# A change to a kernel

A Trainium2 kernel in Tile for eight cores. Each change is traced through the code before it is run; then its result is given, and at the end why.

## The inputs

From the reference program:

~~~python
kernel_name = 'mk_seq_postln_d1_jaxref_r8_39c0b5'
~~~

The reference program's inputs, by name, type and shape, before any split over the cores:

~~~text
L0_attn_x: bfloat16 [1, 2048, 128]
L0_attn_W_dq: bfloat16 [64, 128]
L0_attn_W_uq: bfloat16 [128, 64]
L0_attn_W_dkv: bfloat16 [64, 128]
L0_attn_W_uk: bfloat16 [128, 64]
L0_attn_W_uv: bfloat16 [128, 64]
L0_attn_W_o: bfloat16 [128, 128]
L0_ffn_w_router: bfloat16 [128, 8]
L0_ffn_wi: bfloat16 [8, 128, 512]
L0_ffn_wo: bfloat16 [8, 512, 128]
~~~

## The kernel

This version passes the check below.

~~~python
from concourse import mybir
import concourse.bass as bass
F32 = mybir.dt.float32
BF = mybir.dt.bfloat16
F16 = mybir.dt.float16
I32 = mybir.dt.int32
U32 = mybir.dt.uint32
ALU = mybir.AluOpType
AF = mybir.ActivationFunctionType
AX = mybir.AxisListType
ET = mybir.EngineType
RG = [list(range(8))]
SCALE = 8.0 ** -0.5
EPS = 1e-5
CAP = 80.0
HEAD = 155.0
TOP = 212.0
SAFE = 1e-30
def input_shard_spec():
    return {"L0_attn_W_o": (("core_a", "core_b", "hbm"), None)}
def exchange(tc, o, i, **k):
    with tc.collective(replica_groups=RG, shared_outs=[o], sems=1) as cc:
        (r,) = cc.sems
        inc = cc.remote_dma_broadcast_einops(o, i, remote_sem=r, **k)
        cc.wait_inc(r, inc, acquire=[o])
def kernel(tc, ins, outs):
    nc = tc.nc
    with tc.sbuf_pool(name="const", bufs=1) as cp, tc.sbuf_pool(name="work", bufs=1) as wp, \
            tc.psum_pool(name="ps", bufs=1) as ps:
        with tc.manual_schedule(engines={ET.PE, ET.Activation}):
            body(tc, nc, ins, outs[0], cp, wp, ps)
def body(tc, nc, ins, out, cp, wp, ps):
    x = ins["L0_attn_x"]
    V_, A_, T_, G_ = nc.vector, nc.scalar, nc.tensor, nc.gpsimd
    def sb(shape, dt, name):
        return cp.tile(shape, dt, name=name)
    def tmp(shape, dt, name, bufs=2):
        return wp.tile(shape, dt, name=name, tag=name, bufs=bufs)
    cnt = [2]
    def bank(i):
        return ps.tile([128, 512], F32, name=f"bank{i}", tag=f"bank{i}", bufs=1, offset=2048 * i)
    def pair():
        i = cnt[0] % 3
        cnt[0] += 1
        return i
    def stile():
        i = pair()
        return ps.tile([128, 2, 512], F32, name=f"pair{i}", tag=f"pair{i}", bufs=1, offset=4096 * i)
    def stwo():
        i = pair()
        return bank(2 * i), bank(2 * i + 1)
    def mtile():
        return bank(7)
    iop = sb([128, 1], I32, "iop")
    ioc = sb([128, 128], F32, "ioc")
    wuq = sb([128, 64], BF, "wuq")
    wuk = sb([128, 64], BF, "wuk")
    wuv = sb([128, 64], BF, "wuv")
    wdq = sb([64, 128], BF, "wdq")
    wdkv = sb([64, 128], BF, "wdkv")
    wo_s = sb([16, 128], BF, "wo_s")
    xt = sb([128, 2, 8, 128], BF, "xt")
    warm = sb([128, 128], BF, "warm")
    A_.preload_act_table_set("natural_log_exp_and_others")
    nc.sync.dma_start(out=wuq[:], in_=ins["L0_attn_W_uq"][:, :])
    nc.sync.dma_start(out=wuk[:], in_=ins["L0_attn_W_uk"][:, :])
    nc.sync.dma_start(out=wdq[:], in_=ins["L0_attn_W_dq"][:, :])
    nc.sync.dma_start(out=wdkv[:], in_=ins["L0_attn_W_dkv"][:, :])
    for hf in range(2):
        nc.sync.dma_start(out=xt[:, hf], in_=x[0, 1024 * hf:1024 * hf + 1024, :].rearrange("(p j) c -> p j c", j=8))
    V_.memset(warm[:], 0.5)
    G_.iota(iop[:], [[0, 1]], base=0, channel_multiplier=1)
    G_.iota(ioc[:], [[1, 128]], base=0, channel_multiplier=0, allow_small_or_imprecise_dtypes=True)
    G_.dma_start(out=wo_s[:], in_=ins["L0_attn_W_o"][:, :])
    G_.dma_start(out=wuv[:], in_=ins["L0_attn_W_uv"][:, :])
    pid_v = V_.partition_id()
    pid_g = G_.partition_id()
    pid_s = nc.sync.partition_id()
    iopf = sb([128, 1], F32, "iopf")
    V_.tensor_copy(iopf[:], iop[:])
    idf = sb([128, 128], F32, "idf")
    V_.tensor_scalar(idf[:], ioc[:], iopf[:, 0:1], None, ALU.is_equal)
    idb = sb([128, 128], BF, "idb")
    V_.tensor_copy(idb[:], idf[:])
    PH = sb([128, 4, 32], F16, "PH")
    PL = sb([128, 4, 32], F16, "PL")
    G_.memset(PH[:], 0.0)
    G_.memset(PL[:], 0.0)
    wdqs = sb([64, 16], F32, "wdqs")
    G_.tensor_copy(wdqs[:], wdq[:, bass.ds(pid_g * 16, 16)])
    wdkv32 = sb([64, 128], F32, "wdkv32")
    G_.tensor_copy(wdkv32[:], wdkv[:])
    CP = sb([128, 4, 4, 128], F16, "CP")
    G_.memset(CP[:, 1], 0.0)
    V = sb([128, 16, 2, 9], F32, "V")
    G_.memset(V[:, :, :, 8:9], 1.0)
    qmi = sb([128, 1], I32, "qmi")
    V_.tensor_single_scalar(qmi[:], iop[:], 31, ALU.bitwise_and)
    qm = sb([128, 1], F32, "qm")
    V_.tensor_copy(qm[:], qmi[:])
    row0 = sb([128, 1], F32, "row0")
    t0 = sb([128, 1], F32, "t0")
    t1 = sb([128, 1], F32, "t1")
    mnk = sb([128, 1], F32, "mnk")
    mnq = sb([128, 1], F32, "mnq")
    idh = sb([128, 128], F16, "idh")
    hkm = sb([128, 2, 128], F16, "hkm")
    hm = sb([128, 2], F32, "hm")
    hbi = sb([128, 1], I32, "hbi")
    hb = sb([128, 1], F32, "hb")
    WSC = bank(6)
    def keep_warm(n, cols=512, dst=None):
        for _ in range(n):
            T_.matmul((WSC if dst is None else dst)[:, 0:cols], warm[:],
                      warm[:].unsqueeze(1).to_broadcast([128, cols // 128, 128]), start=True, stop=True)
    keep_warm(5)
    keep_warm(1, 128)
    m = mtile()
    T_.matmul(m[0:64, 0:128], wuq[:], idb[:], start=True, stop=True)
    T_.matmul(m[0:64, 128:192], wuq[:], wuk[:], start=True, stop=True)
    keep_warm(2)
    U = sb([64, 64], F32, "U")
    V_.tensor_copy(U[:], m[0:64, 128:192])
    uqs = sb([64, 16], BF, "uqs")
    V_.tensor_copy(uqs[:], m[0:64, bass.ds(pid_v * 16, 16)])
    V_.tensor_single_scalar(row0[:], qm[:], 0.0, ALU.is_equal)
    V_.tensor_single_scalar(t0[:], qm[:], 9.0, ALU.is_ge)
    V_.tensor_single_scalar(t1[:], qm[:], 17.0, ALU.is_ge)
    V_.tensor_single_scalar(hbi[:], iop[:], 5, ALU.logical_shift_right)
    V_.tensor_single_scalar(mnq[:], t1[:], -1.0, ALU.mult)
    V_.tensor_sub(mnk[:], t1[:], t0[:])
    V_.tensor_copy(hb[:], hbi[:])
    w = mtile()
    T_.matmul(w[0:64, 64:80], U[:], wdqs[:], start=True, stop=True)
    T_.matmul(w[:, 0:16], wdq[:], uqs[:], start=True, stop=True)
    keep_warm(1)
    kv = sb([64, 16], F32, "kv")
    V_.tensor_copy(kv[:], w[0:64, 64:80])
    V_.tensor_add(mnk[:], mnk[:], row0[:])
    for h in range(2):
        V_.tensor_single_scalar(hm[:, h:h + 1], hb[:], float(h), ALU.is_equal)
    V_.tensor_copy(idh[:], idf[:])
    T_.matmul(w[:, 16:32], wdkv32[:], kv[:], start=True, stop=True)
    w4 = w[:, 0:32].rearrange("p (g d) -> p g d", g=4).unsqueeze(2).to_broadcast([128, 4, 3, 8])
    PH4 = PH[:, :, 1:25].rearrange("p g (a d) -> p g a d", a=3)
    PL4 = PL[:, :, 1:25].rearrange("p g (a d) -> p g a d", a=3)
    V_.tensor_copy(PH4, w4)
    V_.tensor_tensor(PL4, w4, PH4, ALU.subtract)
    xT = sb([128, 2048], BF, "xT")
    def transpose_x(g, dst):
        hf, lo = g // 2, 64 * (g % 2)
        sv = dst.rearrange("c (p j) -> c j p", j=8)
        for j in range(8):
            T_.matmul(sv[:, j, :], xt[lo:lo + 64, hf, j, :], idb[lo:lo + 64, lo:lo + 64], start=True, stop=True)
    QA = sb([128, 2048], F16, "QA")
    KA = sb([128, 2048], F16, "KA")
    WT = {0: PH, 1: PL}
    def project(dst, qk, G):
        cols = slice(512 * G, 512 * G + 512)
        for n in range(2):
            for par in range(2):
                T_.matmul(dst[64 * par:64 * par + 64, :],
                          WT[n][:, 2 * qk:2 * qk + 2, :].rearrange("p h c -> p (h c)"), xT[:, cols],
                          start=n == 0, stop=n == 1)
    kxs = []
    def norm_a(blocks, nv):
        for n_, blk in enumerate(blocks):
            T_.matmul(nv[:, 32 * n_:32 * n_ + 32], xT[:, 128 * blk:128 * blk + 128], PH[:, :, 1:9],
                      start=True, stop=True)
    def norm_b(sq, nb):
        n2 = sb([128, 4, nb], F32, f"n2{len(kxs)}")
        V_.reduce_sum(n2[:].rearrange("p g b -> p b g"), sq[:].rearrange("p (b g d) -> p b g d", b=nb, g=4), axis=AX.X)
        return n2
    def norm_c(n2, nb, nv):
        T_.matmul(nv[0:2 * nb, 384:512], n2[:, 2:4, :].rearrange("p h b -> p (h b)"), idf[:], start=True, stop=True)
        km = tmp([24, 1], F32, "km")
        V_.reduce_max(km[0:2 * nb], nv[0:2 * nb, 384:512], axis=AX.X)
        return km
    def norm_d(km, nb, nv):
        T_.matmul(nv[:, 0:2 * nb], km[0:2 * nb, 0:1].to_broadcast([2 * nb, 128]), idf[0:2 * nb, 0:2 * nb],
                  start=True, stop=True)
        kx = sb([128, 2], F32, f"kx{len(kxs)}")
        V_.reduce_max(kx[:], nv[:, 0:2 * nb].rearrange("p (h b) -> p h b", h=2), axis=AX.X)
        if kxs:
            V_.tensor_tensor(kx[:], kx[:], kxs[-1][:], ALU.max)
        kxs.append(kx)
    def norm_e(n2, nb):
        b9 = tmp([128, 12, 2], F32, "b9")
        V_.scalar_tensor_tensor(b9[:, 0:nb], n2[:, 0:2, :].rearrange("p h b -> p b h"), 9.05,
                                kxs[-1][:].unsqueeze(1).to_broadcast([128, nb, 2]), ALU.mult, ALU.mult)
        bi = tmp([128, 12, 2], I32, "bi")
        V_.tensor_single_scalar(bi[:, 0:nb], b9[:, 0:nb].bitcast(I32), 1, ALU.logical_shift_right)
        bs = sb([128, nb, 2], I32, f"bs{len(kxs)}")
        V_.tensor_single_scalar(bs[:], bi[:, 0:nb], 0x1FC00000, ALU.add)
        return bs
    def sample(G, hq, dst):
        for i in range(1 if G == 0 else 0, 4):
            T_.matmul(dst[:, 128 * i:128 * i + 128], hq[:, 128 * i:128 * i + 128], hkm[:, :, 0:64],
                      start=True, stop=True)
    def sample0(hq, dst):
        T_.matmul(dst[:, 0:256], hq[:, 0:128], hkm[:].rearrange("p h k -> p (h k)"), start=True, stop=True)
        for h in range(2):
            T_.matmul(dst[:, 128 * h:128 * h + 128], idb[:], negm[:], start=False, stop=True, skip_group_check=True)
    def ref_max(cm, dst, i0):
        V_.reduce_max(cm[:, i0:4].rearrange("p i h -> p (i h)"),
                      dst[:, 128 * i0:512].rearrange("p (i h k) -> p (i h) k", i=4 - i0, h=2), axis=AX.X)
    def ref_place(G, cm, bs, b0):
        i0 = 1 if G == 0 else 0
        cr = tmp([128, 4, 2], F32, "cr")
        V_.scalar_tensor_tensor(cr[:, i0:4], bs[:].bitcast(F32)[:, b0 + i0:b0 + 4, :], -3 * (TOP + HEAD), cm[:, i0:4],
                                ALU.add, ALU.max)
        if i0:
            V_.tensor_copy(cr[:, 0, :], cm[:, 0, :])
        V_.tensor_scalar(CP[:, G].rearrange("p i (a h z) -> p i a h z", a=2, h=2)[:, :, :, :, 0],
                         cr[:].unsqueeze(2).to_broadcast([128, 4, 2, 2]), -1.0 / 3, -HEAD, ALU.mult, ALU.add)
    def place_ref(G, dst):
        for i in range(4):
            T_.matmul(dst[:, 128 * i:128 * i + 128], CP[:, G, i, :], idh[:], start=False, stop=True,
                      skip_group_check=True)
    def low(dst, hi, mn, src):
        V_.scalar_tensor_tensor(dst, hi, mn[:, 0:1], src, ALU.mult, ALU.add)
    def hik(dst, src, act):
        if act:
            A_.activation(dst, src, AF.Identity, bias=row0[:, 0:1])
        else:
            V_.tensor_scalar(dst, src, row0[:, 0:1], None, ALU.add)
    def hiq(dst, src, act):
        if act:
            A_.activation(dst, src, AF.Copy)
        else:
            V_.tensor_copy(dst, src)
    def qc(G):
        return slice(512 * G, 512 * G + 512)
    WVh = sb([128, 16], F16, "WVh")
    WVl = sb([128, 16], F16, "WVl")
    woT = sb([128, 16], BF, "woT")
    kvv = sb([64, 16], F32, "kvv")
    def value_weights_a(m):
        T_.matmul(m[:, 0:16], wo_s[:], idb[0:16, 0:16], start=True, stop=True)
        A_.activation(woT[:], m[:, 0:16], AF.Copy)
    def value_weights_b(m):
        T_.matmul(m[0:64, 16:32], wuv[:], woT[:], start=True, stop=True)
        A_.activation(kvv[:], m[0:64, 16:32], AF.Copy)
    def value_weights_c(m):
        T_.matmul(m[:, 32:48], wdkv32[:], kvv[:], start=True, stop=True)
        A_.activation(WVh[:], m[:, 32:48], AF.Copy)
        V_.tensor_tensor(WVl[:], m[:, 32:48], WVh[:], ALU.subtract)
    negm = sb([128, 128], BF, "negm")
    negT = sb([128, 128], BF, "negT")
    hk0 = sb([128, 512], F16, "hk0")
    hk1 = sb([128, 512], F16, "hk1")
    hq0 = sb([128, 512], F16, "hq0")
    hq1 = sb([128, 512], F16, "hq1")
    bk0, bq1, bx0, bx1, bx2, bx3 = bank(0), bank(1), bank(2), bank(3), bank(4), bank(5)
    nv = WSC
    transpose_x(0, bx0[:])
    A_.activation(xT[:, 0:512], bx0[:], AF.Copy)
    transpose_x(1, bx1[:])
    V_.tensor_copy(xT[:, 512:1024], bx1[:])
    bw = mtile()
    value_weights_a(bw)
    project(bk0[:], 1, 0)
    for h in range(2):
        A_.activation(hkm[:, h, :], bk0[:, 0:128], AF.Copy, scale=hm[:, h:h + 1])
    value_weights_b(bw)
    project(bq1[:], 0, 1)
    hiq(hq1[:], bq1[:], False)
    norm_a(range(8), nv)
    sq = sb([128, 256], F32, "sq8a")
    A_.activation(sq[:], nv[:, 0:256], AF.Square)
    n2 = norm_b(sq, 8)
    value_weights_c(bw)
    hik(hk0[:], bk0[:], True)
    ms = bank(3)
    sample(1, hq1, ms[:])
    km = norm_c(n2, 8, nv)
    cm1 = tmp([128, 4, 2], F32, "cm")
    ref_max(cm1, ms, 0)
    bk1 = bank(2)
    project(bk1[:], 1, 1)
    norm_d(km, 8, nv)
    bs = norm_e(n2, 8)
    ref_place(1, cm1, bs, 4)
    bq0 = WSC
    project(bq0[:], 0, 0)
    hiq(hq0[:], bq0[:], True)
    transpose_x(2, bx2[:])
    transpose_x(3, bx3[:])
    A_.activation(xT[:, 1024:1536], bx2[:], AF.Copy)
    A_.activation(xT[:, 1536:2048], bx3[:], AF.Copy)
    low(KA[:, qc(0)], hk0[:], mnk, bk0[:])
    hik(hk1[:], bk1[:], True)
    place_ref(1, bq1[:])
    low(QA[:, qc(1)], hq1[:], mnq, bq1[:])
    sel = sb([128, 18], F32, "sel")
    mT = sb([128, 128], F32, "mT")
    W15 = sb([128, 15, 128], BF, "W15")
    Wp = sb([128, 8, 128], BF, "Wp")
    onesb = sb([128, 128], BF, "onesb")
    epst = sb([128, 1], F32, "epst")
    wr = sb([128, 8], BF, "wr")
    wr32 = sb([128, 8], F32, "wr32")
    wrc = sb([128, 8], F32, "wrc")
    cen = sb([128, 128], F32, "cen")
    xo = sb([128, 2, 128], BF, "xo")
    wi = sb([128, 8, 512], BF, "wi")
    wo = sb([128, 8, 4, 128], BF, "wo")
    nc.sync.dma_start(out=xo[:], in_=x[0, :, :].rearrange("(T p r) c -> p T r c", T=2, r=8)[:, :, bass.ds(pid_s, 1), :])
    nc.sync.dma_start(out=wr[:], in_=ins["L0_ffn_w_router"][:, :])
    for hh in range(2):
        nc.sync.dma_start(out=wi[:, 4 * hh:4 * hh + 4, :],
                          in_=ins["L0_ffn_wi"][4 * hh:4 * hh + 4].rearrange("e h f -> h e f"))
        nc.sync.dma_start(out=wo[:, 4 * hh:4 * hh + 4, :, :],
                          in_=ins["L0_ffn_wo"][4 * hh:4 * hh + 4].rearrange("e (p f) h -> p e f h", f=4))
    G_.memset(CP[:, 0], 0.0)
    G_.tensor_scalar(negm[:], ioc[:], iopf[:, 0:1], -1e30, ALU.is_gt, ALU.mult)
    G_.tensor_scalar(negT[:], ioc[:], iopf[:, 0:1], -1e30, ALU.is_lt, ALU.mult)
    G_.tensor_scalar(mT[:], ioc[:], iopf[:, 0:1], None, ALU.is_ge)
    G_.memset(CP[:, 2:4], 0.0)
    G_.memset(epst[:], EPS)
    strict = sb([128, 128], BF, "strict")
    G_.tensor_scalar(strict[:], ioc[:], iopf[:, 0:1], None, ALU.is_gt)
    G_.tensor_copy(W15[:, 0:8, :], strict[:].unsqueeze(1).to_broadcast([128, 8, 128]))
    incl = sb([128, 128], BF, "incl")
    G_.tensor_copy(incl[:], mT[:])
    G_.tensor_copy(W15[:, 8:15, :], incl[:].unsqueeze(1).to_broadcast([128, 7, 128]))
    G_.tensor_copy(Wp[:].rearrange("p s q -> p (s q)"),
                   W15[:].rearrange("p s q -> p (s q)")[:, bass.ds(pid_g * 128, 1024)])
    G_.memset(onesb[:], 1.0)
    G_.tensor_copy(wr32[:], wr[:])
    G_.tensor_single_scalar(cen[:], idf[:], 1.0 / 128, ALU.subtract)
    tgt = sb([128, 1], F32, "tgt")
    def consts():
        V_.tensor_scalar(hbi[:], iop[:], 5, 1, ALU.logical_shift_right, ALU.bitwise_and)
        V_.tensor_copy(hb[:], hbi[:])
        V_.scalar_tensor_tensor(tgt[:], hb[:], 9.0, qm[:], ALU.mult, ALU.add)
        V_.scalar_tensor_tensor(tgt[:], t0[:], -100.0, tgt[:], ALU.mult, ALU.add)
        V_.tensor_scalar(sel[:], ioc[:, 0:18], tgt[:, 0:1], None, ALU.is_equal)
    def router_const():
        m = mtile()
        T_.matmul(m[:, 0:8], cen[:], wr32[:], start=True, stop=True)
        V_.tensor_copy(wrc[:], m[:, 0:8])
    def values(b0, nb, m=None):
        m = mtile() if m is None else m
        for n_ in range(nb):
            blk = b0 + n_
            for n, W_ in enumerate((WVh, WVl)):
                T_.matmul(m[:, 16 * n_:16 * n_ + 16], xT[:, 128 * blk:128 * blk + 128], W_[:], start=n == 0, stop=n == 1)
        V_.tensor_copy(V[:, b0:b0 + nb, :, 0:8], m[:, 0:16 * nb].rearrange("p (b h d) -> p b h d", b=nb, h=2))
    st = {}
    def late_q(G):
        m = mtile()
        project(m[:], 0, G)
        q32 = tmp([128, 512], F32, "q32")
        V_.tensor_copy(q32[:], m[:])
        hq_ = tmp([128, 512], F16, "hql")
        G_.tensor_copy(hq_[:], q32[:])
        G_.tensor_tensor(QA[:, qc(G)], hq_[:], mnq[:, 0:1].to_broadcast([128, 512]), ALU.mult)
        qp = sb([128, 512], F16, f"qp{G}")
        G_.tensor_tensor(qp[:], QA[:, qc(G)], q32[:], ALU.add)
        st["hq%d" % G], st["qp%d" % G] = hq_, qp
    def late_place(G):
        m = mtile()
        for i in range(4):
            T_.matmul(m[:, 128 * i:128 * i + 128], CP[:, G, i, :], idh[:], start=True, stop=True)
        V_.tensor_tensor(QA[:, qc(G)], m[:], st["qp%d" % G][:], ALU.add)
    def late_k(G):
        m = mtile()
        hk_ = tmp([128, 512], F16, "hkl", 1)
        project(m[:], 1, G)
        hik(hk_[:], m[:], False)
        low(KA[:, qc(G)], hk_[:], mnk, m[:])
    def late_sample(G, b0):
        cm = tmp([128, 4, 2], F32, "cm")
        m = mtile()
        sample(G, st["hq%d" % G], m[:])
        ref_max(cm, m, 0)
        ref_place(G, cm, st["bs8"], b0)
    def group0_a():
        cm = tmp([128, 4, 2], F32, "cm")
        m, m0 = mtile(), bank(3)
        sample(0, hq0, m[:])
        sample0(hq0, m0)
        ref_max(cm, m, 1)
        V_.reduce_max(cm[:, 0, :], m0[:, 0:256].rearrange("p (h k) -> p h k", h=2), axis=AX.X)
        ref_place(0, cm, bs, 0)
        low(KA[:, qc(1)], hk1[:], mnk, bk1[:])
    def group0_b():
        place_ref(0, bq0[:])
        low(QA[:, qc(0)], hq0[:], mnq, bq0[:])
    def norm8_a():
        m = mtile()
        norm_a(range(8, 16), m[:])
        nqk = tmp([128, 256], F32, "nqk")
        V_.tensor_copy(nqk[:], m[:, 0:256])
        sq = sb([128, 256], F32, "sq8b")
        V_.tensor_tensor(sq[:], nqk[:], nqk[:], ALU.mult)
        st["sq8"] = sq
    def norm8_c():
        st["n8"] = norm_b(st["sq8"], 8)
        st["km"] = norm_c(st["n8"], 8, mtile())
    def norm8_d():
        norm_d(st["km"], 8, mtile())
        st["bs8"] = norm_e(st["n8"], 8)
    st["yt"] = WSC
    def units(G):
        full = [[[(j, 0, 512, 0)], [(j + 1, 0, 512, 0)]] for j in range(0, 4 * G, 2)]
        return full + [[[(4 * G, 0, 512, 0)], [(4 * G + 1, 128, 384, 0)]],
                       [[(4 * G + 2, 256, 256, 0), (4 * G + 3, 384, 128, 256)]]]
    def scores(G, unit, exact=False):
        ts = [stile() for _ in unit]
        for t, tile_ in zip(ts, unit):
            for (j, off, wdt, col) in tile_:
                for h in range(2):
                    r = 32 * (2 * (j % 2) * (len(tile_) == 1) + h)
                    T_.matmul(t[:, h, col:col + wdt], KA[r:r + 32, 128 * j:128 * j + 128],
                              QA[r:r + 32, 512 * G + off:512 * G + off + wdt], start=True, stop=True)
                if (j == 0 and G == 0) or (exact and j >= 4 * G):
                    for h in range(2):
                        T_.matmul(t[:, h, col:col + 128], idb[:], negT[:], start=False, stop=True, skip_group_check=True)
        Ps = []
        for t, tile_ in zip(ts, unit):
            wtot = sum(c[2] for c in tile_)
            P = tmp([128, 2, 512], F32, "P", 9)
            A_.activation(P[:, :, 0:wtot], t[:, :, 0:wtot], AF.Exp, scale=SCALE)
            Ps.append(P)
        return Ps
    def mask(G, unit, Ps):
        for P, tile_ in zip(Ps, unit):
            for (j, off, wdt, col) in tile_:
                if j >= 4 * G and j > 0:
                    G_.tensor_tensor(P[:, :, col:col + 128], P[:, :, col:col + 128],
                                     mT[:].unsqueeze(1).to_broadcast([128, 2, 128]), ALU.mult)
    def pv(G, unit, Ps):
        yt = st["yt"]
        for P, tile_ in zip(Ps, unit):
            for (j, off, wdt, col) in tile_:
                for h in range(2):
                    r = 32 * (2 * (j % 2) + h)
                    T_.matmul(yt[r:r + 9, off:off + wdt], V[:, j, h, :], P[:, h, col:col + wdt],
                              start=j < 2, stop=j >= 4 * G + 2)
    Y = sb([128, 2, 8, 16], F32, "Y")
    def finish_a(G, last):
        ysb = tmp([128, 512], F32, "ysb")
        yt = st["yt"]
        if last:
            A_.activation(ysb[:], yt[:], AF.Copy)
        else:
            V_.tensor_copy(ysb[:], yt[:])
        if G == 1:
            V_.memset(yt[64:128, 0:128], 0.0)
        st["ysb"] = ysb
    okc = sb([128, 2], F32, "okc")
    def finish_b(G, exact=False):
        b = G % 2
        ysb = st["ysb"]
        m = mtile()
        mv = m[:, 0:144].rearrange("p (s c) -> p s c", s=8)
        yv = ysb[:].rearrange("p (t s) -> p s t", s=8)
        for a in range(2):
            for S in range(8):
                p0 = 64 * b + 32 * a
                T_.matmul(mv[p0:p0 + 32, S, :], yv[:, S, 32 * a:32 * a + 32], sel[:], start=True, stop=True)
        rng = slice(64 * b, 64 * b + 64)
        mvh = mv[rng].rearrange("p s (h c) -> p s h c", h=2)
        rec = tmp([128, 8, 2], F32, "rec")
        V_.reciprocal(rec[rng], mvh[:, :, :, 8])
        yn = tmp([128, 8, 16], F32, "yn")
        V_.tensor_tensor(yn[rng].rearrange("p s (h d) -> p s h d", h=2), mvh[:, :, :, 0:8],
                         rec[rng].unsqueeze(3).to_broadcast([64, 8, 2, 8]), ALU.mult)
        exchange(tc, Y[rng, G // 2], yn[rng], rearrange="R p S c -> S p R c")
        if not exact:
            ok = tmp([128, 8, 2], F32, "ok")
            V_.tensor_single_scalar(ok[rng], mvh[:, :, :, 8], SAFE, ALU.is_ge)
            V_.tensor_reduce(okc[rng, G // 2:G // 2 + 1], ok[rng].rearrange("p s h -> p (s h)"), axis=AX.X, op=ALU.min)
    def ln_stats(z, name):
        s6 = tmp([128, 6], F32, name + "s")
        V_.bn_stats(s6[:], z)
        mv = tmp([128, 2], F32, name + "m")
        V_.bn_aggr(mv[:], s6[:])
        lnv = tmp([128, 1], F32, name + "l")
        A_.activation(lnv[:], mv[:, 1:2], AF.Ln, bias=epst[:, 0:1])
        r = tmp([128, 1], F32, name + "r")
        A_.activation(r[:], lnv[:], AF.Exp, scale=-0.5)
        return mv, r
    def ln_apply(dst, z, mv, r):
        V_.tensor_scalar(dst, z, mv[:, 0:1], r[:, 0:1], ALU.subtract, ALU.mult)
    x1 = sb([128, 2, 128], F32, "x1")
    OUT = sb([128, 2, 128], BF, "OUT")
    ALLO = sb([128, 2, 8, 128], BF, "ALLO")
    mo = [dict(), dict()]
    def moe_z(T):
        z = tmp([128, 128], F32, "z")
        zs = tmp([128, 1], F32, "zs")
        V_.scalar_tensor_tensor(z[:], Y[:, T].rearrange("p r c -> p (r c)"), 1.0, xo[:, T, :], ALU.mult, ALU.add,
                                accum_out=zs[:])
        m = bank((7, 0)[T])
        T_.matmul(m[:, 0:128], z[:], idf[:], start=True, stop=True)
        mo[T].update(z=z, zm=m, zs=zs)
    def moe_zc(T):
        z, zs = mo[T]["z"], mo[T]["zs"]
        nm = tmp([128, 1], F32, "nm")
        V_.tensor_single_scalar(nm[:], zs[:], -1.0 / 128, ALU.mult)
        zc = tmp([128, 128], F32, "zc")
        V_.tensor_scalar(zc[:], z[:], nm[:, 0:1], None, ALU.add)
        zT = tmp([128, 128], F32, "zT")
        V_.tensor_copy(zT[:], mo[T]["zm"][:, 0:128])
        m = bank((7, 2)[T])
        T_.matmul(m[:, 0:128], zc[:], idf[:], start=True, stop=True)
        xTb = tmp([128, 128], BF, "xTb")
        if T == 1:
            A_.activation(xTb[:], m[:, 0:128], AF.Copy)
        else:
            V_.tensor_copy(xTb[:], m[:, 0:128])
        mo[T].update(zc=zc, zT=zT, xTb=xTb)
    def moe_logits(T):
        m = bank((7, 1)[T])
        T_.matmul(m[:, 0:8], mo[T]["zT"][:], wrc[:], start=True, stop=True)
        lg = m
        mx = tmp([128, 8], F32, "mx")
        ix = tmp([128, 8], U32, "ix")
        V_.max_with_indices(mx[:], ix[:], lg[:, 0:8])
        mk17 = tmp([128, 17], BF, "mk")
        mk = mk17[:, 0:16].rearrange("p (k e) -> p k e", k=2)
        V_.tensor_tensor(mk17[:, 16:17], okc[:, 0:1], okc[:, T:T + 1], ALU.mult)
        V_.tensor_tensor(mk, ioc[:, 0:8].unsqueeze(1).to_broadcast([128, 2, 8]),
                         ix[:, 0:2].unsqueeze(2).to_broadcast([128, 2, 8]), ALU.is_equal)
        MA = tmp([128, 8, 17], BF, "MA")
        exchange(tc, MA[:], mk17[:], repeat="R p c -> S p R c")
        mo[T].update(MA=MA, mk=mk, mx=mx)
        mo[T]["lnm"], mo[T]["lnr"] = ln_stats(mo[T]["zc"][:], "ln1")
        ln_apply(x1[:, T, :], mo[T]["zc"][:], mo[T]["lnm"], mo[T]["lnr"])
    def moe_gates(T):
        mx, mk, r = mo[T]["mx"], mo[T]["mk"], mo[T]["lnr"]
        nmx = tmp([128, 1], F32, "nmx")
        V_.tensor_scalar(nmx[:], mx[:, 0:1], r[:, 0:1], -1.0, ALU.mult, ALU.mult)
        ex = tmp([128, 8], F32, "ex")
        sm = tmp([128, 1], F32, "sm")
        A_.activation(ex[:], mx[:], AF.Exp, bias=nmx[:, 0:1], scale=r[:, 0:1], accum_out=sm[:])
        rs = tmp([128, 1], F32, "rs")
        V_.reciprocal(rs[:], sm[:])
        gt = tmp([128, 2], F32, "gt")
        V_.tensor_scalar(gt[:], ex[:, 0:2], rs[:, 0:1], r[:, 0:1], ALU.mult, ALU.mult)
        gm = tmp([128, 2, 8], F32, "gm")
        V_.tensor_tensor(gm[:], mk, gt[:].unsqueeze(2).to_broadcast([128, 2, 8]), ALU.mult)
        mo[T]["gm"] = gm
    bad = sb([1, 1], I32, "bad")
    def moe_pos(T):
        MA, gm = mo[T]["MA"], mo[T]["gm"]
        pos = mtile()
        for k in range(8):
            T_.matmul(pos[:, 0:16], Wp[:, k, :], MA[:, 7 - k, 0:16], start=k == 0, stop=False)
        for k in range(8):
            T_.matmul(pos[:, 8:16], onesb[:], MA[:, k, 0:8], start=False, stop=k == 7)
        if T == 1:
            for k in range(8):
                T_.matmul(pos[0:1, 16:17], onesb[:, 0:1], MA[:, k, 16:17], start=k == 0, stop=k == 7)
        cb2 = tmp([128, 16], F32, "cb2")
        V_.scalar_tensor_tensor(cb2[:], pos[:, 0:16], CAP, gm[:].rearrange("p k e -> p (k e)"), ALU.is_lt, ALU.mult)
        cb = tmp([128, 8], F32, "cb")
        V_.tensor_add(cb[:], cb2[:, 0:8], cb2[:, 8:16])
        mo[T]["cb"] = cb
        if T == 1:
            V_.tensor_scalar(bad[:], pos[0:1, 16:17], -1.0, 1024.0, ALU.mult, ALU.add)
    def ffn_in(T, e, hp, act):
        for f in range(4):
            T_.matmul(hp[:, 128 * f:128 * f + 128], wi[:, e, f::4], mo[T]["xTb"][:], start=True, stop=True)
        hT = tmp([128, 512], BF, "hT%d" % T, 6)
        if act:
            A_.activation(hT[:], hp, AF.Relu)
        else:
            V_.tensor_relu(hT[:], hp)
        mo[T]["h%d" % e] = hT
    def ffn_out(T, e, o):
        hT = mo[T]["h%d" % e]
        for f in range(4):
            T_.matmul(o, hT[:, 128 * f:128 * f + 128], wo[:, e, f, :], start=f == 0, stop=f == 3)
    def combine(T, e, o):
        if e == 0:
            mo[T]["acc"] = tmp([128, 128], F32, "acc")
        acc = mo[T]["acc"]
        V_.scalar_tensor_tensor(acc[:], o, mo[T]["cb"][:, e:e + 1], x1[:, T, :] if e == 0 else acc[:], ALU.mult, ALU.add)
    def moe_end(T):
        acc = mo[T]["acc"]
        mv, r = ln_stats(acc[:], "ln2")
        ln_apply(OUT[:, T, :], acc[:], mv, r)
        exchange(tc, ALLO[:, T], OUT[:, T, :], repeat="R p c -> S p R c")
        nc.sync.dma_start(out=out[0, 1024 * T:1024 * T + 1024, :].rearrange("(p r) c -> p (r c)", r=8),
                          in_=ALLO[:, T].rearrange("p r c -> p (r c)"))
    def ffn0_in(e):
        m = mtile()
        ffn_in(0, e, m[:], False)
    def ffn0_out(*es):
        m = mtile()
        for n_, e in enumerate(es):
            ffn_out(0, e, m[:, 128 * n_:128 * n_ + 128])
        for n_, e in enumerate(es):
            combine(0, e, m[:, 128 * n_:128 * n_ + 128])
    def ffn_all(T):
        Oa, Ob = bank(4), bank(5)
        def o1(e):
            return (Oa if e < 4 else Ob)[:, 128 * (e % 4):128 * (e % 4) + 128]
        ffn_in(T, 0, bank(3)[:], True)
        moe_logits(T)
        ffn_in(T, 1, bank(0)[:], True)
        ffn_in(T, 2, bank(2)[:], True)
        ffn_in(T, 3, bank(1)[:], False)
        moe_gates(T)
        ffn_out(T, 0, o1(0))
        ffn_out(T, 1, o1(1))
        ffn_in(T, 4, bank(3)[:], True)
        ffn_in(T, 5, bank(0)[:], False)
        ffn_out(T, 2, o1(2))
        ffn_out(T, 3, o1(3))
        ffn_in(T, 6, bank(2)[:], True)
        ffn_in(T, 7, bank(1)[:], True)
        ffn_out(T, 4, o1(4))
        ffn_out(T, 5, o1(5))
        moe_pos(T)
        ffn_out(T, 6, o1(6))
        ffn_out(T, 7, o1(7))
        cb = mo[T]["cb"]
        tt = tmp([128, 3, 128], F32, "tt", 1)
        for e in range(3):
            A_.activation(tt[:, e, :], o1(e), AF.Copy, scale=cb[:, e:e + 1])
        G_.tensor_tensor(tt[:, 0, :], tt[:, 0, :], tt[:, 1, :], ALU.add)
        G_.tensor_tensor(tt[:, 0, :], tt[:, 0, :], tt[:, 2, :], ALU.add)
        acc = tmp([128, 128], F32, "acc")
        V_.scalar_tensor_tensor(acc[:], o1(3), cb[:, 3:4], x1[:, T, :], ALU.mult, ALU.add)
        for e in range(4, 7):
            V_.scalar_tensor_tensor(acc[:], o1(e), cb[:, e:e + 1], acc[:], ALU.mult, ALU.add)
        V_.tensor_tensor(acc[:], acc[:], tt[:, 0, :], ALU.add)
        V_.scalar_tensor_tensor(acc[:], o1(7), cb[:, 7:8], acc[:], ALU.mult, ALU.add)
        mo[T]["acc"] = acc
    def L(f, *a):
        return lambda: f(*a)
    steps = [(G, u) for G in (1, 0, 2, 3) for u in units(G)]
    def warm0(n):
        return lambda: keep_warm(n, dst=WSC)
    fills = {
        0: ([group0_a], [L(values, 0, 8)]),
        1: ([group0_b], [L(late_q, 2)]),
        2: ([], [norm8_a]),
        3: ([consts], [norm8_c]),
        4: ([norm8_d], [L(late_sample, 2, 0)]),
        5: ([L(late_place, 2)], []),
        6: ([L(finish_b, 1)], [L(late_k, 2)]),
        7: ([router_const], [L(values, 8, 8)]),
        8: ([L(finish_b, 0)], [L(late_q, 3)]),
        9: ([], [L(moe_z, 0)]),
        10: ([L(moe_zc, 0)], [L(late_sample, 3, 4)]),
        11: ([L(late_place, 3)], [L(late_k, 3)]),
        12: ([L(moe_logits, 0)], [L(ffn0_in, 0)]),
        13: ([L(moe_gates, 0)], [L(ffn0_in, 1)]),
        14: ([L(finish_b, 2)], [L(moe_pos, 0)]),
        15: ([L(ffn0_out, 0, 1)], [L(ffn0_in, 2)]),
        16: ([L(ffn0_in, 3)], [L(ffn0_out, 2, 3)]),
        17: ([L(ffn0_in, 4)], [L(ffn0_in, 5)]),
        18: ([L(ffn0_out, 4, 5)], [L(ffn0_in, 6)]),
        19: ([L(ffn0_in, 7)], [L(ffn0_out, 6, 7)]),
        20: ([], [L(moe_end, 0)]),
    }
    N = len(steps)
    Pq = {}
    nxt = 0
    for k in range(N + 2):
        if k < N:
            Pq[k] = scores(*steps[k], exact=k >= N - 2)
        if 0 < k <= N - 2:
            p = k - 1
            mask(*steps[p], Pq[p])
        for f in fills.get(k, ([], []))[0]:
            f()
        while nxt < N and nxt + 2 <= k:
            G, u = steps[nxt]
            pv(G, u, Pq.pop(nxt))
            nxt += 1
            if nxt == N or steps[nxt][0] != G:
                finish_a(G, nxt == N)
        for f in fills.get(k, ([], []))[1]:
            f()
    finish_b(3)
    moe_z(1)
    moe_zc(1)
    ffn_all(1)
    moe_end(1)
    flag = nc.values_load(bad[0:1, 0:1], min_val=0, max_val=1024)
    with tc.If(flag > 0):
        cm = sb([128, 4, 2, 5], F32, "cmx")
        for G in range(4):
            V_.memset(cm[:], -1e30)
            for i in range(4):
                q0 = 512 * G + 128 * i
                for n_, k0 in enumerate(range(0, q0 + 128, 512)):
                    wd = min(512, q0 + 128 - k0)
                    for h in range(2):
                        t = bank(h)
                        T_.matmul(t[:, 0:wd], QA[32 * h:32 * h + 32, q0:q0 + 128], KA[32 * h:32 * h + 32, k0:k0 + wd],
                                  start=True, stop=True)
                        if k0 + wd == q0 + 128:
                            T_.matmul(t[:, wd - 128:wd], idb[:], negm[:], start=False, stop=True,
                                      skip_group_check=True)
                        V_.reduce_max(cm[:, i, h, n_:n_ + 1], t[:, 0:wd], axis=AX.X)
            cr = tmp([128, 4, 2], F32, "cr")
            V_.reduce_max(cr[:], cm[:], axis=AX.X)
            V_.tensor_scalar(CP[:, G].rearrange("p i (a h z) -> p i a h z", a=2, h=2)[:, :, :, :, 0],
                             cr[:].unsqueeze(2).to_broadcast([128, 4, 2, 2]), -1.0, None, ALU.mult)
            m = mtile()
            for i in range(4):
                T_.matmul(m[:, 128 * i:128 * i + 128], CP[:, G, i, :], idh[:], start=True, stop=True)
            V_.tensor_tensor(QA[:, qc(G)], m[:], QA[:, qc(G)], ALU.add)
        for G in (1, 0, 2, 3):
            for unit in units(G):
                pv(G, unit, scores(G, unit, True))
            finish_a(G, False)
            finish_b(G, True)
        for T in range(2):
            moe_z(T)
            moe_zc(T)
            ffn_all(T)
            moe_end(T)
~~~

## The check

Each version is built for the chip and then run in the instruction-level simulator with its race detector on. The run must end, and the outputs must be finite and agree with the reference within bounds. A version can fail by a data race, a semaphore race, a deadlock, NaN or inf, wrong values, a read of memory that it has not written, or a refusal by the build. The simulator fills memory that was never written with NaN and refuses most reads of bytes that still belong to an earlier tile. Tile gives a tile its slot at its first write; tiles of one tag take their slots in the order in which the code first writes them, while other ready work may be reordered; a deadlock over slots is found when the kernel is built.

## Change 1, to the kernel above

~~~diff
--- before.py
+++ after.py
@@ -37,10 +37,12 @@
     def tmp(shape, dt, name, bufs=2):
         return wp.tile(shape, dt, name=name, tag=name, bufs=bufs)
     cnt = [2]
+    ring, rest = [0, 1, 2], [7]
+    mcnt = [0]
     def bank(i):
         return ps.tile([128, 512], F32, name=f"bank{i}", tag=f"bank{i}", bufs=1, offset=2048 * i)
     def pair():
-        i = cnt[0] % 3
+        i = ring[cnt[0] % len(ring)]
         cnt[0] += 1
         return i
     def stile():
@@ -50,7 +52,8 @@
         i = pair()
         return bank(2 * i), bank(2 * i + 1)
     def mtile():
-        return bank(7)
+        mcnt[0] += 1
+        return bank(rest[mcnt[0] % len(rest)])
     iop = sb([128, 1], I32, "iop")
     ioc = sb([128, 128], F32, "ioc")
     wuq = sb([128, 64], BF, "wuq")
@@ -494,7 +497,7 @@
         zs = tmp([128, 1], F32, "zs")
         V_.scalar_tensor_tensor(z[:], Y[:, T].rearrange("p r c -> p (r c)"), 1.0, xo[:, T, :], ALU.mult, ALU.add,
                                 accum_out=zs[:])
-        m = bank((7, 0)[T])
+        m = bank(0) if T else mtile()
         T_.matmul(m[:, 0:128], z[:], idf[:], start=True, stop=True)
         mo[T].update(z=z, zm=m, zs=zs)
     def moe_zc(T):
@@ -505,7 +508,7 @@
         V_.tensor_scalar(zc[:], z[:], nm[:, 0:1], None, ALU.add)
         zT = tmp([128, 128], F32, "zT")
         V_.tensor_copy(zT[:], mo[T]["zm"][:, 0:128])
-        m = bank((7, 2)[T])
+        m = bank(2) if T else mtile()
         T_.matmul(m[:, 0:128], zc[:], idf[:], start=True, stop=True)
         xTb = tmp([128, 128], BF, "xTb")
         if T == 1:
@@ -514,7 +517,7 @@
             V_.tensor_copy(xTb[:], m[:, 0:128])
         mo[T].update(zc=zc, zT=zT, xTb=xTb)
     def moe_logits(T):
-        m = bank((7, 1)[T])
+        m = bank(1) if T else mtile()
         T_.matmul(m[:, 0:8], mo[T]["zT"][:], wrc[:], start=True, stop=True)
         lg = m
         mx = tmp([128, 8], F32, "mx")
@@ -597,11 +600,12 @@
         for n_, e in enumerate(es):
             combine(0, e, m[:, 128 * n_:128 * n_ + 128])
     def ffn_all(T):
-        Oa, Ob = bank(4), bank(5)
+        O = (bank(4), bank(5), WSC)
         def o1(e):
-            return (Oa if e < 4 else Ob)[:, 128 * (e % 4):128 * (e % 4) + 128]
+            b, n_ = ((0, e), (1, e - 3), (2, e - 5))[(e >= 3) + (e >= 5)]
+            return O[b][:, 128 * n_:128 * n_ + 128]
+        moe_logits(T)
         ffn_in(T, 0, bank(3)[:], True)
-        moe_logits(T)
         ffn_in(T, 1, bank(0)[:], True)
         ffn_in(T, 2, bank(2)[:], True)
         ffn_in(T, 3, bank(1)[:], False)
@@ -615,8 +619,8 @@
         ffn_in(T, 6, bank(2)[:], True)
         ffn_in(T, 7, bank(1)[:], True)
         ffn_out(T, 4, o1(4))
+        moe_pos(T)
         ffn_out(T, 5, o1(5))
-        moe_pos(T)
         ffn_out(T, 6, o1(6))
         ffn_out(T, 7, o1(7))
         cb = mo[T]["cb"]
@@ -626,11 +630,13 @@
         G_.tensor_tensor(tt[:, 0, :], tt[:, 0, :], tt[:, 1, :], ALU.add)
         G_.tensor_tensor(tt[:, 0, :], tt[:, 0, :], tt[:, 2, :], ALU.add)
         acc = tmp([128, 128], F32, "acc")
+        acc2 = tmp([128, 128], F32, "acc2")
         V_.scalar_tensor_tensor(acc[:], o1(3), cb[:, 3:4], x1[:, T, :], ALU.mult, ALU.add)
-        for e in range(4, 7):
-            V_.scalar_tensor_tensor(acc[:], o1(e), cb[:, e:e + 1], acc[:], ALU.mult, ALU.add)
-        V_.tensor_tensor(acc[:], acc[:], tt[:, 0, :], ALU.add)
+        V_.scalar_tensor_tensor(acc[:], o1(4), cb[:, 4:5], acc[:], ALU.mult, ALU.add)
+        V_.scalar_tensor_tensor(acc[:], o1(5), cb[:, 5:6], acc[:], ALU.mult, ALU.add)
+        V_.scalar_tensor_tensor(acc2[:], o1(6), cb[:, 6:7], tt[:, 0, :], ALU.mult, ALU.add)
         V_.scalar_tensor_tensor(acc[:], o1(7), cb[:, 7:8], acc[:], ALU.mult, ALU.add)
+        V_.tensor_tensor(acc[:], acc[:], acc2[:], ALU.add)
         mo[T]["acc"] = acc
     def L(f, *a):
         return lambda: f(*a)
@@ -661,9 +667,12 @@
         20: ([], [L(moe_end, 0)]),
     }
     N = len(steps)
+    K2 = 6
     Pq = {}
     nxt = 0
     for k in range(N + 2):
+        if k == K2:
+            ring[:], rest[:] = [0, 1], [7, 4, 5]
         if k < N:
             Pq[k] = scores(*steps[k], exact=k >= N - 2)
         if 0 < k <= N - 2:
@@ -679,7 +688,9 @@
                 finish_a(G, nxt == N)
         for f in fills.get(k, ([], []))[1]:
             f()
+    rest[:] = [7]
     finish_b(3)
+    keep_warm(5)
     moe_z(1)
     moe_zc(1)
     ffn_all(1)
~~~

### Trace

1. The diff, hunk by hunk.
- Allocator: `ring`, `rest` and `mcnt` are added. `pair()` picks from `ring`, and `mtile()` picks from `rest` by a counter. These touch PSUM tags pair0 to pair2 and bank4, bank5, bank7.
- `moe_z`, `moe_zc`, `moe_logits`: T = 0 takes `mtile()` instead of bank 7. T = 1 keeps banks 0, 2 and 1.
- `ffn_all`: the eight outputs go to banks 4, 5 and WSC (bank 6). `moe_logits` moves ahead of `ffn_in(T, 0, ...)`, and `moe_pos` ahead of `ffn_out(T, 5, ...)`.
- The accumulation chain gains `acc2`, a new work tag with two buffers of 512 bytes per partition.
- Loop: at k = 6, `ring` becomes [0, 1] and `rest` becomes [7, 4, 5]. After the loop `rest` is [7], and `keep_warm(5)` writes WSC.

2. Are the new names bound when used? `ring[:], rest[:] = ...` mutates the lists that the closures hold, so no rebinding occurs. `mcnt[0] += 1` has the same form. Before k = 6, `mcnt[0] % 1` is 0, so every mtile is bank 7 and `cnt[0] % 3` is the old rotation.

3. Steps by group: G = 1 has 4 units (k = 0..3), G = 0 has 2 (k = 4, 5), G = 2 has 6 (k = 6..11) and G = 3 has 8 (k = 12..19). N = 20, and each unit takes two pairs. With `cnt` starting at 2, k = 0 takes pairs 2 and 0; k = 4 (cnt 10, 11) takes 1 and 2; k = 5 (cnt 12, 13) takes 0 and 1. At k = 6 cnt is 14, and 14 % 2 = 0, so pairs 0 and 1. Each later step also takes 0 then 1, ending at k = 19.

4. Does a mtile in bank 4 or 5 meet a live score tile? Pair 2 covers bytes 8192 to 12287, which are banks 4 and 5. Its last user is k = 4, read by `A_.activation(P[:, :, 0:wtot], t[:, :, 0:wtot], AF.Exp, ...)` in that step. The first mtile after the switch is in `finish_b(1)` at k = 6. A bank tile after a pair tile at the same offset already occurs in the tail, where `bank(4)` and `bank(5)` follow pair 2. Both live in one address space with tracked dependencies, and that exp lies earlier in program order, so the wait can be met.

5. Can a two-entry ring deadlock? `scores` takes both tiles first, then writes pair 0, then pair 1. At k = 7 the first write to pair 0 needs the k = 6 exp on pair 0, which stands earlier in ACT's order and depends on k = 6 matmuls earlier in PE's order. PE and ACT follow code order, so every edge points backward. The cost is less overlap only. P keeps nine buffers, with at most three steps of two tiles pending.

6. Does any mtile stay live across another mtile of the same bank?
- `late_q`, `late_k`, `late_place`, `late_sample`, `values`, the norm pieces, `finish_b`, `moe_pos` and `ffn0_out` read their tile entirely within their own call.
- The exception is `zm` of `moe_z(0)`, taken at the end of k = 9 and read at k = 10 by `V_.tensor_copy(zT[:], mo[T]["zm"][:, 0:128])`. That copy precedes the next `mtile()` in `moe_zc`, and nothing between them calls `mtile()`; the k = 10 scores take banks 0 to 3.
- In the conditional block `rest` is [7], and the same order holds there.
All first writes of these tiles are PE matmuls in code order, so slots are granted in that order.

7. Are banks 4 and 5 free for the tail? The last loop users are the `ffn0_*` tiles up to k = 19, whose reads are `V_.tensor_relu` and `combine`. After the loop `finish_b(3)` and `moe_pos(1)` use bank 7. `ffn_all` allocates new bank4 and bank5 tiles whose first writers wait for those reads.

8. WSC as an output bank: is it still the attention accumulator? `pv` for G = 3 ends in the loop, and `A_.activation(ysb[:], yt[:], AF.Copy)` reads it in `finish_a(3, True)`. `keep_warm(5)` comes later and writes the same tile object, so the write-after-read wait is generated. The pv groups were stopped at j = 14 (quadrants 0, 1) and j = 15 (quadrants 2, 3), since `stop=j >= 4 * G + 2`, so no group is left open. Warm values are 128 × 0.25 = 32, finite, and `warm` was filled by the memset.

9. Output mapping: e = 0..2 gives index 0, columns 0, 128, 256; e = 3, 4 gives index 1, columns 0, 128; e = 5..7 gives index 2, columns 0, 128, 256. All are distinct. Each group runs `start=f == 0` to `stop=f == 3` back to back. The Trainium skill's PSUM page states that such a start clears bits over the whole bank and quadrants but leaves data in place, so finished neighbours survive. ACT reads bank 4 while DVE reads banks 5 and 6, so those two no longer share a bank for e = 3.

10. In the conditional block, `pv` on WSC comes before `ffn_all`, after the earlier `ffn_all(1)` reads. G = 1 runs first with j = 0, 1 over all 512 columns, start set. The `V_.memset(yt[64:128, 0:128], 0.0)` still precedes G = 0. Old FFN values are overwritten where they matter and are finite elsewhere.

11. `moe_logits(1)` first: its `zT` comes from `moe_zc(1)`, and `wrc` from k = 7. Bank 1 is released after `max_with_indices`, before `ffn_in(T, 3, bank(1)[:], False)`. ACT now runs Ln and Exp before the first Relu; both need only `zc` statistics from DVE. The exchange is issued earlier in code, but still after the `finish_b(3)` exchange, in the same order on all cores.

12. `moe_pos` before `ffn_out` 5: it needs `MA` (the exchange) and `gm` (from `moe_gates`, earlier). Neither depends on outputs 5 to 7. Its bank 7 tile waits for the `finish_b(3)` reads, already issued.

13. The sum: `acc` is x1 + e3 + e4 + e5 + e7; `acc2` is e6 + `tt[:, 0]` (e0 + e1 + e2); the final add joins them. All eight experts appear once. Each `scalar_tensor_tensor` has one PSUM tensor input, the rest in SBUF. `acc2` is written in full before its read, and 1 KiB more SBUF per partition is small growth.

14. Weighing. No open fault remains. The riskiest new access is bank 6 serving FFN outputs after attention; it is closed by the `finish_a` read on the same tile, ordered before `keep_warm(5)`. The rotation into banks 4 and 5 is closed by `ring` dropping pair 2 at the same k. The forecast is a pass.

Verdict before the run: it passes the check (chance of passing: 88 in 100).

### Result

The version passed the check.

## Why change 1 passed

A near version deadlocked:

~~~text
concourse.bass_interp.DeadlockException: Deadlock detected!
Tile bank6_1154 (needed by I-1295, InstMatmult from kernel.py::580) is waiting for a slot of tag 'bank6' (without tag= or offset=, a tile's tag is its name) of pool 'ps' (bufs=1); all of that tag's slots are held by bank6_165.
If the tiles on a line above must be live at the same time, raise bufs= for their tag or give some of them another tag.
If tiles on the same bytes must be live at the same time, give one of them other bytes, for example with offset= or a larger ring window.
[cut]
~~~

From that version to this one:

~~~diff
--- before.py
+++ after.py
@@ -601,5 +601,5 @@
             combine(0, e, m[:, 128 * n_:128 * n_ + 128])
     def ffn_all(T):
-        O = (bank(4), bank(5), bank(6))
+        O = (bank(4), bank(5), WSC)
         def o1(e):
             b, n_ = ((0, e), (1, e - 3), (2, e - 5))[(e >= 3) + (e >= 5)]
~~~

The easiest place to break was the third output bank in `O = (bank(4), bank(5), WSC)`. Bank 6 already has a tile: `WSC = bank(6)`, also reached through `st["yt"] = WSC`. That tile's life does not end with attention. Under `with tc.If(flag > 0):` the code again runs `pv(G, unit, scores(G, unit, True))` and `finish_a`, which write and read it, and this stands after `ffn_all(1)` in code order.

Using `WSC` itself asks for no slot, only for waits on earlier accesses such as the copy in `finish_a`.

The near version wrote `bank(6)` there. The message shows the effect: `bank6_1154` waits for the one slot of tag `bank6`, held by `bank6_165`, which is the `WSC` tile since the only other line printed above that creates a `bank(6)` is the near version's own, which makes the waiting tile. The waiting `InstMatmult` is likely the first one of `ffn_out(T, 5, o1(5))`.

The slot frees only after the conditional `pv` matmuls, which stand behind it on the tensor engine, kept in code order by `tc.manual_schedule`. So the cycle closes while building. The deciding rule, from the message and the code, is that with `bufs=1` a tile keeps its slot until its last access, later arms included.

On a chip. No chip run of this version is shown, and a pass in the simulator leaves that open.

The trace in hindsight. The forecast was right. Step 8, with step 10, decided it: the same tile object is reused and the conditional `pv` writes it again. Neither says that a fresh `bank(6)` tile would wait for ever.
Step 3 is false in "each unit takes two pairs": the unit `[[(4 * G + 2, 256, 256, 0), (4 * G + 3, 384, 128, 256)]]` holds one tile. So k = 4 takes 0 and 1, k = 5 takes 2, and cnt is 12 at k = 6. "Each later step also takes 0 then 1" fails too: k = 11 takes only 0, k = 12 takes 1 then 0, k = 19 only 1. Step 5 repeats this in "then writes pair 0, then pair 1", which does not hold from k = 11 on; the edges still point backward.
Step 4 is false in "Its last user is k = 4": it is k = 5, whose exp still precedes the first new mtile at k = 6.
The pass in the simulator bears out the rotation all the same.

To carry over. When a change reuses a PSUM bank whose single-slot tile is already live, look for that tile's last access, including in a conditional block later in the code; a new tile of that tag cannot be written before it, while the existing tile can.
